# A change to a kernel

A Trainium2 kernel in raw Bass. Each change is traced through the code before it is run; then its result is given, and at the end why.

## The inputs

The reference program's inputs, by name, type and shape:

~~~text
x: float32 [625, 768]
src: int32 [10000]
dst: int32 [10000]
edge_type_4: int32 [10000]
L0_gnn_W1: float32 [4, 768, 768]
L0_gnn_root1: float32 [768, 768]
L0_gnn_b1: float32 [768]
L0_gnn_W2: float32 [4, 768, 768]
L0_gnn_root2: float32 [768, 768]
L0_gnn_b2: float32 [768]
L0_gnn_W3: float32 [4, 768, 768]
L0_gnn_root3: float32 [768, 768]
L0_gnn_b3: float32 [768]
L1_gnn_W1: float32 [768, 768]
L1_gnn_b1: float32 [768]
L1_gnn_W2: float32 [768, 768]
L1_gnn_b2: float32 [768]
L2_gnn_W1: float32 [768, 1024]
L2_gnn_a_src1: float32 [4, 256]
L2_gnn_a_dst1: float32 [4, 256]
L2_gnn_b1: float32 [1024]
L2_gnn_g1: float32 [1024]
L2_gnn_be1: float32 [1024]
L2_gnn_Wr1: float32 [768, 1024]
L2_gnn_br1: float32 [1024]
L2_gnn_W2: float32 [1024, 768]
L2_gnn_a_src2: float32 [1, 768]
L2_gnn_a_dst2: float32 [1, 768]
L2_gnn_b2: float32 [768]
L2_gnn_g2: float32 [768]
L2_gnn_be2: float32 [768]
L2_gnn_Wr2: float32 [1024, 768]
L2_gnn_br2: float32 [768]
L3_gnn_W1: float32 [768, 768]
L3_gnn_a_src1: float32 [8, 96]
L3_gnn_a_dst1: float32 [8, 96]
L3_gnn_b1: float32 [768]
L3_gnn_W2: float32 [768, 768]
L3_gnn_a_src2: float32 [1, 768]
L3_gnn_a_dst2: float32 [1, 768]
L3_gnn_b2: float32 [768]
~~~

## The kernel

This version passes the check below. Parts that the changes do not touch are left out, as marked.

~~~python
from contextlib import ExitStack
import concourse.bass as bass
from concourse import mybir
F32 = mybir.dt.float32
F32R = mybir.dt.float32r
BF16 = mybir.dt.bfloat16
FP16 = mybir.dt.float16
I32 = mybir.dt.int32
I16 = mybir.dt.int16
ALU = mybir.AluOpType
ACT = mybir.ActivationFunctionType
AX = mybir.AxisListType
N = 625
D = 768
E = 10000
BP = 125
NB = N // BP
KC = D // 128
HW = 384
NREL = 4
RLAYERS = 3
ET = E // BP
PAIRS = 2
BUCKETS = PAIRS * NB
BLOCK_TILES = 88
GROUP = BLOCK_TILES // 2
# ... lines 27 to 30 left out
BATCH = 8
BATCHES = ET // BATCH
DIGITS = 7
GROUP_WORDS = -(-GROUP // DIGITS)
# ... lines 35 to 37 left out
WRING = 10
OH_RING = 10
RAW = 5
# ... lines 41 to 48 left out
NC = N + 1
# ... lines 50 to 53 left out
HX = HW + 2
def gemm_chunks(k, pieces):
    return k * len(pieces)
WPITCH = HW + 2 * HEADS3
# ... lines 58 to 68 left out
        self.index = g.index + 1 if g else 0
# ... lines 70 to 150 left out
class Memory:
    def __init__(self, nc):
# ... lines 153 to 158 left out
        wh = 1536
        wl = wh + WRING * WPITCH * 4
# ... lines 161 to 172 left out
        self.wh, self.wl = self.wh_pads[:, :, 0:HW], self.wl_pads[:, :, 0:HW]
        self.raw = at("w_raw", [128, RAW, HW], F32, raw)
        self.xh = at("xT_hi", [128, KC, NX], F32R, x)
        self.xl = at("xT_lo", [128, KC, NX], F32R, x + 15072)
# ... lines 177 to 182 left out
        self.hh = at("h_hi", [128, 2, HX], F32R, h)
        self.hl = at("h_lo", [128, 2, HX], F32R, h + 3104)
# ... lines 185 to 193 left out
        self.init_cols = at("init_columns", [128, 512], BF16, ah + 47680)
        self.oh_src = at("onehot_src", [128, BLOCK_TILES, BP + 1], BF16, al)
# ... lines 196 to 214 left out
        self.word_i = edge("tile_words", [128, 3 * GROUP_WORDS + 1], I32, 3168)
# ... lines 216 to 237 left out
        self.before = at("strictly_before", [128, BP], BF16, tail + 3072)
        self.init_rows = at("init_rows", [128, BP], BF16, tail + 3328)
# ... lines 240 to 262 left out
        self.added_i = at("added_relation", [128, 1], I32, tail + 3712)
# ... lines 264 to 307 left out
def program(nc, x, src, dst, etype, weights, rgcn_bias, gcn_bias, vec, out):
    ctx = ExitStack()
    with ctx:
        nc.disable_value_cache = True
        mem = Memory(nc)
        ps = ctx.enter_context(nc.psum_tensor("psum", [128, 8 * 512], F32))
        def sem(name):
            return ctx.enter_context(nc.semaphore(name))
        consts_ready = sem("consts_ready")
# ... lines 317 to 320 left out
        edges_ready = sem("edges_ready")
        bounds_ready = sem("bounds_ready")
        key_steps = sem("key_steps")
# ... lines 324 to 329 stand in the diff
        columns_ready = sem("columns_ready")
        ranked = sem("ranked")
        same_ready = sem("same_ready")
# ... lines 333 to 338 left out
        place_ready = sem("place_ready")
        onehot_ready = sem("onehot_ready")
        onehot_used = sem("onehot_used")
        sweep_done = sem("sweep_done")
        sweep_read = sem("sweep_read")
# ... lines 344 to 347 left out
        early_root = sem("early_root")
        early_read = sem("early_read")
# ... lines 350 to 360 left out
        raw_loaded = [sem(f"raw_loaded{i}") for i in range(RAW)]
        w_hi_ready = sem("w_hi_ready")
        w_lo_ready = sem("w_lo_ready")
        w_used = sem("w_used")
# ... lines 365 to 367 left out
        xT_lo_ready = sem("xT_lo_ready")
# ... lines 369 to 390 left out
        UNITS = 2 * NB
# ... lines 392 to 396 left out
        TAIL = NC - 512
        SWEEPS = 3
        READS = NB + 2
        PER_SWEEP = NB
        MASK_HALVES = ((0, 3 * BP), (3 * BP, N))
        def bank(b, a=0, e=512, p=BP):
            return ps[0:p, b * 512 + a:b * 512 + e]
        def rows(t, m, a, e):
            return t[0:BP, m, a:e]
        def nodes(m):
            return slice(m * BP, (m + 1) * BP)
        def unit(k, m, i):
            return [(c, m) for c in range(i * (k // 2), (i + 1) * (k // 2))]
        def unit_out(t, u):
            return t[:, u[0][0]:u[-1][0] + 1, nodes(u[0][1])]
# ... lines 412 to 421 left out
        def ring_bank(u):
            return 5 + u % 2
# ... lines 424 to 430 stand in the diff
                out += [("fill", b), ("perms", b)]
                if 0 <= b - 2 < NB:
                    out.append(("turn", b - 2))
                if 0 <= b - 4 < NB:
                    out.append(("lower", b - 4))
            out += [("weights", 0, RAW), ("sorted",)]
            for s in range(SWEEPS):
                for t in range(GROUP):
# ... lines 439 to 444 stand in the diff
                        out.append(("odd", s - 1, (t - 14) // 5))
                out.append(("sweep", s))
                if s < SWEEPS - 1:
                    out.append(("root",) + roots.pop(0))
# ... lines 449 to 579 left out
        def _(sp):
# ... lines 581 to 586 left out
            def load(c, slot, first=False):
                if not first:
                    sp.wait_ge(w_lo_ready, c - RAW + 1)
# ... lines 590 to 618 left out
        def _(pool):
# ... lines 620 to 623 left out
            nc.gpsimd.memset(mem.before[:, :], 1.0).then_inc(consts_ready, 1)
            pool.wait_ge(consts_ready, 1)
            nc.gpsimd.affine_select(out=mem.ident[:, :], in_=mem.ident[:, :], compare_op=ALU.not_equal, fill=1.0,
                                    base=0, pattern=[[-1, 128]], channel_multiplier=1)
            nc.gpsimd.affine_select(out=mem.before[:, :], in_=mem.before[:, :], compare_op=ALU.is_gt, fill=0.0,
                                    base=0, pattern=[[1, BP]], channel_multiplier=-1).then_inc(consts_ready, 1)
# ... lines 630 to 638 left out
            nc.gpsimd.memset(mem.init_rows[0:2, :], -float(MIDDLE))
            nc.gpsimd.memset(mem.init_cols[0:2, :], 1.0).then_inc(consts_ready, 1)
            nc.gpsimd.iota(mem.tile_no[:, :, :], pattern=[[128 * GROUP, PAIRS], [128, GROUP_WORDS * DIGITS]], base=0,
                           channel_multiplier=0, allow_small_or_imprecise_dtypes=True)
            nc.gpsimd.memset(mem.lower[:, :, :], 128.0).then_inc(consts_ready, 1)
            pool.wait_ge(consts_ready, 4)
            nc.gpsimd.affine_select(out=mem.lower[:, :, :], in_=mem.lower[:, :, :], compare_op=ALU.is_gt, fill=0.0,
                                    base=0, pattern=[[1, BUCKETS], [-1, BUCKETS]], channel_multiplier=0
                                    ).then_inc(consts_ready, 1)
            pool.wait_ge(blocks_known, 1)
# ... lines 649 to 654 stand in the diff
                keyed[0] += 1
                ins.then_inc(key_steps, 1)
                pool.wait_ge(key_steps, keyed[0])
# ... lines 658 to 678 left out
            def place_tiles():
# ... lines 680 to 682 left out
                words = [mem.word_f[0:1, i * GROUP_WORDS:(i + 1) * GROUP_WORDS] for i in range(3)]
                both = mem.word_f[0:1, 0:PAIRS * GROUP_WORDS]
                pool.wait_ge(sizes_ready, 1)
                nc.gpsimd.tensor_scalar(mem.word_i[0:1, 3 * GROUP_WORDS:], swap, float(GROUP * (BP + 1)), None, ALU.mult)
# ... lines 687 to 695 left out
                place_step(nc.gpsimd.tensor_tensor(words[2], words[1], words[0], ALU.subtract))
                place_step(nc.gpsimd.tensor_scalar(words[2], words[2], swap, None, ALU.mult))
                place_step(nc.gpsimd.tensor_tensor(words[2], words[2], words[0], ALU.add))
                nc.gpsimd.tensor_scalar(mem.word_i[0:1, 0:3 * GROUP_WORDS], mem.word_f[0:1, :], 128.0, None, ALU.mult
                                        ).then_inc(place_ready, 1)
            place_tiles()
            def first_lower(a, e):
                for c in range(a, e):
                    pool.wait_ge(w_hi_ready, c + 1)
# ... lines 705 to 711 stand in the diff
                pool.wait_ge(raw_loaded[raw_slot], 16 * turn)
                pool.sem_inc(pool_turn, 1)
                nc.gpsimd.tensor_copy(mem.wh[:, slot, :], mem.raw[:, raw_slot, :]).then_inc(w_hi_ready, 1)
                pool.wait_ge(w_hi_ready, c + 1)
                nc.gpsimd.tensor_tensor(mem.wl[:, slot, :], mem.raw[:, raw_slot, :],
                                        mem.wh[:, slot, :].bitcast(F32), ALU.subtract).then_inc(w_lo_ready, 1)
            def split_loop(c0, c1):
                with pool.Fori(c0 // WRING, c1 // WRING) as i:
                    for j in range(WRING):
                        split(i * WRING + j, j, j % RAW, i * (WRING // RAW) + j // RAW + 1)
            def split_lo(c0, c1):
                for c in range(c0, c1):
                    pool.wait_ge(w_hi_ready, c + 1)
                    nc.gpsimd.tensor_tensor(mem.wl[:, c % WRING, :], mem.raw[:, c % RAW, :],
                                            mem.wh[:, c % WRING, :].bitcast(F32), ALU.subtract).then_inc(w_lo_ready, 1)
            pool.wait_ge(w_lo_ready, 2 * WRING)
            split_loop(2 * WRING, ACT_SPLITS)
# ... lines 729 to 814 left out
        def _(act):
# ... lines 816 to 821 left out
            act.wait_ge(consts_ready, 1)
# ... lines 823 to 825 left out
            def read_bank(m):
                nc.scalar.activation(mem.packed[0:BP, m, 0:512], bank(m), ACT.Copy).then_inc(sweep_read, 1)
            def read_tails(s):
                act.wait_ge(sweep_done, s + 1)
                act.wait_ge(decoded, s * PER_SWEEP)
                nc.scalar.activation(mem.packed[0:BP, 0:4, 512:NC],
                                     bank(5).rearrange("p (m n) -> p m n", m=4)[:, :, 0:TAIL], ACT.Copy
                                     ).then_inc(sweep_read, 1)
                nc.scalar.activation(mem.packed[0:BP, 4, 512:NC], bank(6, 0, TAIL), ACT.Copy).then_inc(sweep_read, 1)
            def read_odd(s, m):
                t = mem.snapped[0:BP, m % 2, :]
                act.wait_ge(sweep_read, s * READS + (m + 3 if s == SWEEPS - 1 else READS))
                nc.scalar.activation(t, mem.packed[0:BP, m, :], ACT.Copy, bias=SNAP, scale=1.0 / BASE
                                     ).then_inc(snapped, 1)
                act.wait_ge(snapped, s * NB + m + 1)
                if s < 2:
                    o = mem.cnt[0:BP, 2 * s + 1, m, :]
                else:
                    o = mem.odd[0:BP, m, :]
                nc.scalar.activation(o, t, ACT.Copy, bias=-SNAP).then_inc(odd_ready, 1)
            def root_out(f, m):
                act.wait_ge(early_root, f * NB + m + 1)
                nc.scalar.activation(mem.xn[0:BP, m, f * HW:(f + 1) * HW], bank(7, 0, HW), ACT.Copy
                                     ).then_inc(early_read, 1)
# ... lines 850 to 858 left out
            def first_split(a, e):
                for c in range(a, e):
                    act.wait_ge(raw_loaded[c % RAW], 16 * (c // RAW + 1))
                    if c >= WRING:
                        act.wait_ge(w_used, c - WRING + 1)
                    nc.scalar.activation(mem.wh[:, c % WRING, :], mem.raw[:, c % RAW, :], ACT.Copy
                                         ).then_inc(w_hi_ready, 1)
            def sources(tiles):
                act.wait_ge(negatives_ready, 1)
                at = MADE_BY_ACT.index(tiles[0])
                for i, (s, t) in enumerate(tiles):
                    n = s * GROUP + t
                    if at + i >= 4:
                        act.wait_ge(source_ready, at + i - 3)
                    nc.scalar.activation(mem.apart[:, (at + i) % 4, :], mem.iota[:, 0:BP], ACT.Abs, bias=mem.neg_src[:, n:n + 1]
                                         ).then_inc(apart_ready, 1)
                for i, (s, t) in enumerate(tiles):
                    n = s * GROUP + t
# ... lines 877 to 882 stand in the diff
                if step[0] == "turn":
                    turn_hi(0, KC, mem.xh, ACT.Copy, step[1])
                    if step[1] in (2, 4):
# ... lines 886 to 897 stand in the diff
                    read_tails(step[1])
                    for m in range(NB):
                        read_bank(m)
# ... lines 901 to 921 stand in the diff
                    nc.scalar.activation(mem.ctot[0:BP, :, :], mem.cnt[0:BP, 0, :, 0:N], ACT.Identity,
                                         bias=mem.offset[0:BP, 0:1]).then_inc(ctot_begun, 1)
# ... lines 924 to 927 left out
            def load_chunk(c):
# ... lines 929 to 931 left out
                if k == 0:
                    if n >= 2:
                        ends = [x for x, o in enumerate(PRE) if o[2] == LAYERS[o[0]].k - 1]
# ... lines 935 to 995 left out
            def split_hi(end):
                for c in range(chunks_split[0], min(end, NCHUNKS)):
                    act.wait_ge(raw_loaded[c % RAW], 16 * (c // RAW + 1))
                    act.wait_ge(w_used, c - WRING + 1)
# ... lines 1000 to 1002 left out
            def keep_row(h):
                act.wait_ge(row_sent, h + 1)
                a = row_col(Q0)
                nc.scalar.activation(kept_row(h), ps[0:BP, a:a + N], ACT.Copy, scale=1.0 - SLOPE).then_inc(row_kept, 1)
            def keep_columns(q, h):
# ... lines 1008 to 1012 left out
                nc.scalar.activation(kept_columns(h)[:, 4 * BP:N], ps[0:4, a + 512:a + 512 + BP], ACT.Copy).then_inc(cols_kept, 1)
            def keep_flat(q, h):
# ... lines 1015 to 1019 left out
                nc.scalar.activation(flat_row(h), ps[0:BP, a:a + N], ACT.Copy).then_inc(flat_kept, 1)
# ... lines 1021 to 1035 left out
            def feature_product(q, loads={}):
                n = len(q.pieces)
                for g, bank_ in enumerate(q.banks[0:NB * n]):
# ... lines 1039 to 1056 left out
                    if g == NB - 1:
                        act.wait_ge(al_turned, q.index + 1)
                        w, a = 2 * q.heads, row_col(q)
                        nc.scalar.activation(mem.al_T[0:w, 0:4 * BP], ps[0:w, a:a + 4 * BP], ACT.Copy)
                        nc.scalar.activation(mem.al_T[0:w, 4 * BP:N], ps[0:w, a + 512:a + 512 + BP], ACT.Copy).then_inc(al_copied, 1)
# ... lines 1062 to 1088 left out
            def out_scaled(q, u, dest):
                act.wait_ge(z_ready, (u if q.index == 0 else len(Q0.units) + u // 2) + 1)
# ... lines 1091 to 1097 left out
                nc.scalar.activation(dest, bank(q.out_bank(u), 0, width), ACT.Copy, scale=z).then_inc(part_read, 1)
            def turn_hi_unit(u0, k, dst_hi, n, banks):
                act.wait_ge(turned, u0 + n + 1)
                u = unit(k, n // 2, n % 2)
                nc.scalar.activation(unit_out(dst_hi, u), unit_in(turn_bank(n, banks), u), ACT.Copy).then_inc(xT_hi_ready, 1)
# ... lines 1103 to 1191 left out
            def turn_hi_x3(n):
# ... lines 1193 to 1195 left out
                nc.scalar.activation(unit_out(mem.xh, u), unit_in(X3_BANKS[n], u), ACT.Copy).then_inc(xT_hi_ready, 1)
# ... lines 1197 to 1233 left out
        def _(dve):
            steps = [0]
            def link(ins):
                steps[0] += 1
                ins.then_inc(vchain, 1)
                dve.wait_ge(vchain, steps[0])
            def turn_lo(u0, k, dst_hi, dst_lo, relu, m, banks=RING_BANKS):
                for i in range(2):
# ... lines 1242 to 1249 left out
                    ins.then_inc(xT_lo_ready, 1)
# ... lines 1251 to 1272 left out
            dve.wait_ge(consts_ready, 5)
# ... lines 1274 to 1328 left out
            def onehots(s, t):
# ... lines 1330 to 1335 left out
                nc.vector.tensor_scalar(mem.oh_dst[:, n % OH_RING, 0:N], mem.iota[:, 0:N], mem.dst_pair[:, s, t:t + 1],
                                        None, ALU.is_equal).then_inc(onehot_ready, 1)
            def decode(s, m):
                dve.wait_ge(odd_ready, s * NB + m + 1)
                v = mem.packed[0:BP, m, :]
                if s < PAIRS:
                    nc.vector.scalar_tensor_tensor(mem.cnt[0:BP, 2 * s, m, :], mem.cnt[0:BP, 2 * s + 1, m, :], -float(BASE), v,
                                                   ALU.mult, ALU.add).then_inc(decoded, 1)
                else:
                    e, o = mem.even[0:BP, m % 2, :], mem.odd[0:BP, m, :]
                    link(nc.vector.scalar_tensor_tensor(e, o, -float(BASE), v, ALU.mult, ALU.add))
                    for t, at in ((e, added[0]), (o, added[0] + 1)):
                        c = mem.cnt[0:BP, bass.ds(at, 1), m, :].rearrange("p a n -> p (a n)")
                        ins = nc.vector.scalar_tensor_tensor(c, t, 2.0 * MIDDLE, c, ALU.add, ALU.add)
                    ins.then_inc(decoded, 1)
            added = []
            def weights_lo(a, e):
                if a == WRING:
                    dve.wait_ge(w_lo_ready, WRING)
                for c in range(a, e):
                    dve.wait_ge(w_hi_ready, c + 1)
                    nc.vector.tensor_tensor(mem.wl[:, c % WRING, :], mem.raw[:, c % RAW, :],
                                            mem.wh[:, c % WRING, :].bitcast(F32), ALU.subtract).then_inc(w_lo_ready, 1)
            dve.wait_ge(iota_ready, 1)
            for step in plan:
                if step[0] == "fill":
                    fill(step[1])
                elif step[0] == "sorted":
                    sorted_edges()
                    dve.wait_ge(consts_ready, 6)
# ... lines 1366 to 1376 left out
                elif step[0] == "odd":
                    decode(*step[1:])
            def h_lo(i, m, u, scale=None):
                dve.wait_ge(h_hi_ready, i + 1)
                q, slot = span(m), i % 2
                o, p, h = mem.hl[0:q, slot, 0:HW], bank(ring_bank(u), 0, HW, q), mem.hh[0:q, slot, 0:HW].bitcast(F32)
# ... lines 1383 to 1387 left out
            dve.wait_ge(decoded, PAIRS * PER_SWEEP)
            link(nc.vector.tensor_reduce(mem.row_sum[0:BP, :], mem.cnt[0:BP, :, :, N].rearrange("p r m -> p m r"),
                                         AX.X, ALU.add))
            for j in range(2):
                ins = nc.vector.scalar_tensor_tensor(mem.flag[0:BP, j, :], mem.row_sum[0:BP, :], float(EXACT - NREL * MIDDLE),
# ... lines 1393 to 1404 stand in the diff
                    for j in range(2):
                        nc.vector.tensor_copy(t[:, :, N + j:N + j + 1], t[:, :, bass.ds(chosen[j], 1)].bitcast(F32)
                                              ).then_inc(extra_ready, 1)
            def rows_over():
                dve.wait_ge(top_done, 1)
                link(nc.vector.tensor_reduce(mem.top[0:BP, :],
                                             bank(7, 128, 128 + 2 * BP).rearrange("p (j n) -> p j n", j=2),
                                             AX.X, ALU.max))
                nc.vector.tensor_scalar(mem.top_i[0:1, 0:1], mem.top[0:1, 0:1], -1.0, 0.0, ALU.add, ALU.max)
                nc.vector.tensor_scalar(mem.differ[0:1, 1:2], mem.top[0:1, 1:2], 1.0, -1.0, ALU.max, ALU.mult)
                nc.vector.tensor_tensor(mem.differ[0:BP, 0:1], mem.top[0:BP, 0:1], mem.top[0:BP, 1:2], ALU.add)
                link(nc.vector.tensor_scalar(mem.pick[0:BP, :, BP:BP + 1], mem.node[0:BP, 0, :].unsqueeze(2),
                                             mem.top[0:BP, 0:1], None, ALU.is_equal))
                nc.vector.tensor_scalar(mem.top_i[0:1, 1:2], mem.differ[0:1, 1:2], float(N), None, ALU.add)
                link(nc.vector.tensor_scalar(mem.differ[0:BP, 0:1], mem.differ[0:BP, 0:1], float(N + 1), None,
                                             ALU.not_equal))
                nc.vector.tensor_scalar(mem.pick[0:BP, :, BP + 1:BX], mem.node[0:BP, 1, :].unsqueeze(2),
                                        mem.top[0:BP, 1:2], mem.differ[0:BP, 0:1], ALU.is_equal, ALU.mult
                                        ).then_inc(picks_ready, 1)
                link(nc.vector.tensor_scalar(mem.keep[:, :], mem.node[:, 0, 0:1], float(BP), None, ALU.is_le))
                dve.wait_ge(picks_ready, 1)
# ... lines 1426 to 1431 stand in the diff
                nc.vector.tensor_copy(mem.degs[0:BP, r, :], raw)
                link(nc.vector.tensor_scalar(mem.inv[0:BP, r, :], raw, 1.0, None, ALU.max))
# ... lines 1434 to 1448 left out
            def counts_lo(r, m):
                dve.wait_ge(adj_ready, r * NB + m + 1)
                nc.vector.scalar_tensor_tensor(mem.cnt_lo[0:BP, r % 2, m, :], mem.cnt[0:BP, r, m, :],
                                               mem.offset[0:BP, r // 2:r // 2 + 1], mem.adj[r][0:BP, m, :].bitcast(F32),
                                               ALU.add, ALU.subtract).then_inc(counts_lo_ready, 1)
# ... lines 1454 to 1484 left out
            def relation_sum(l, f, r, m):
# ... lines 1486 to 1491 left out
                elif l == 0:
                    dve.wait_ge(early_read, 2 * NB)
# ... lines 1494 to 1568 left out
            def scores_split(i):
                q = LAYERS[i]
                w, first = 2 * q.heads, q.chunk % WRING
                s = mem.sums[i][:, :, :, :].rearrange("p k s h -> p k (s h)")
                n = min(q.k, WRING - first)
# ... lines 1574 to 1581 left out
            def beside(l, f, i):
                for c in PRE_SLOTS.get((l, f, i), []):
                    score_weights(c)
                r, s = i // NB, i % NB
# ... lines 1586 to 1596 stand in the diff
                        add_counts(i // NB, i % NB)
                    if s == NB - 1:
                        over_rows(2 * r, mem.adj[r], 0, 512)
# ... lines 1600 to 1654 left out
            dve.wait_ge(xT_lo_ready, 2 * UNITS)
            extra_columns()
            for l in range(1, RLAYERS):
# ... lines 1658 to 1663 left out
                if l < RLAYERS - 1:
                    in_steps((lambda m: root_sum(l, 1, m), 0),
                             (lo(l * UNITS + UNITS, relu=True, banks=WIDE_BANKS), 1))
                    dve.wait_ge(xT_lo_ready, (l + 2) * UNITS)
# ... lines 1668 to 1674 left out
            dve.wait_ge(xT_lo_ready, T_L1)
# ... lines 1676 to 1679 left out
            def masks(n):
                m, half = n // 2, n % 2
# ... lines 1682 to 1701 left out
            for layer in range(2):
                for f in range(2):
# ... lines 1704 to 1713 left out
                    elif layer == 0:
                        in_steps((lambda m: gcn_sums(0, 1, m, mem.bias1[0:BP, 0, HW:D]), 0),
                                 (lo(T_L1, relu=True), 2))
                        dve.wait_ge(xT_lo_ready, T_L1 + UNITS)
# ... lines 1718 to 1729 left out
            def scores_begin(q):
# ... lines 1731 to 1735 left out
                dve.wait_ge(al_ready, q.index + 1)
# ... lines 1737 to 1881 left out
            def q1_stat(b, half):
                dve.wait_ge(part_read, Q1.unit0 + 2 * b + half + 1)
# ... lines 1884 to 1931 left out
            def turn_lo_x3(n):
# ... lines 1933 to 1935 left out
                nc.vector.tensor_tensor(unit_out(mem.xl, u), unit_in(X3_BANKS[n], u), unit_out(mem.xh, u).bitcast(F32),
                                        ALU.subtract).then_inc(xT_lo_ready, 1)
# ... lines 1938 to 1958 left out
            def last_half(b, half):
                dve.wait_ge(part_done, Q3.unit0 + 2 * b + half + 1)
# ... lines 1961 to 1985 left out
        def _(pe):
            def of(t):
                return lambda m, c: t[0:BP, m, c * 128:(c + 1) * 128]
            def turn(k, column, u0, m, banks=RING_BANKS):
                for i in range(2):
                    q = 2 * m + i
                    used = [p for p in range(q) if turn_bank(p, banks) == turn_bank(q, banks)]
                    if used:
                        pe.wait_ge(xT_lo_ready, u0 + used[-1] + 1)
# ... lines 1995 to 1999 left out
            def gemm_block(o, xh, xl, m, k, c, static, width, stop, owed=False, cols=nodes):
                for j in range(k):
                    if m == 0:
                        pe.wait_ge(w_lo_ready, c + (j + 1))
                    slot = (static + j) % WRING
                    h, l, wh, wl = xh[:, j, cols(m)], xl[:, j, cols(m)], mem.wh_pads[:, slot, 0:width], mem.wl_pads[:, slot, 0:width]
                    ins = nc.tensor.matmul(o, h, wl, start=(j == 0), stop=False, skip_group_check=True)
                    if owed and j == 0:
                        ins.then_inc(w_used, 1)
                    nc.tensor.matmul(o, l, wh, start=False, stop=False, skip_group_check=True)
                    ins = nc.tensor.matmul(o, h, wh, start=False, stop=stop and j == k - 1, skip_group_check=True)
                    if m == NB - 1 and j < k - 1:
                        ins.then_inc(w_used, 1)
                return ins
            def aggregate(counts, s, slot, i, after_gemm, free=None, width=HW):
                pe.wait_ge(h_lo_ready, i + 1)
                p = span(s)
                for m in range(NB):
# ... lines 2018 to 2021 left out
                    if after_gemm and m == 0:
                        ins.then_inc(w_used, 1)
                    ins = nc.tensor.matmul(o, a, mem.hh[0:p, slot, 0:width], start=False, stop=(s == NB - 1),
                                           skip_group_check=True)
# ... lines 2026 to 2032 left out
            def agg1(layer, f, s, after_gemm):
                n = f * NB + s
                i = H_L1 + layer * 2 * NB + n
                if layer == 0 and n == 0:
                    pe.wait_ge(xT_lo_ready, T_L1)
# ... lines 2038 to 2040 left out
            def count_blocks():
                pe.wait_ge(consts_ready, 2)
# ... lines 2043 to 2045 left out
                for h in range(PAIRS):
                    ins = nc.tensor.matmul(bank(1 + h, 0, NB * ET), mem.before[0:BP, :],
                                           mem.inside[0:BP, h * NB:(h + 1) * NB, :].rearrange("p b t -> p (b t)"),
                                           start=True, stop=False, skip_group_check=True)
# ... lines 2050 to 2053 left out
                for b in range(BUCKETS):
                    ins = nc.tensor.matmul(bank(1 + b // NB, b % NB * ET, (b % NB + 1) * ET),
                                           mem.col_sums[0:ET, b:b + 1].to_broadcast([ET, BP]),
                                           mem.before[0:ET, 0:ET], start=False, stop=True, skip_group_check=True)
                ins.then_inc(ranked, 1)
            def permute(b):
                pe.wait_ge(perm_ready, b + 1)
                for c in range(BATCH):
                    ins = nc.tensor.matmul(bank(0, 0, 2 * BLOCK_TILES, 128), mem.perm[0:BP, b % 2, :, c],
                                           mem.goal[0:BP, b % 2, :, :, c].rearrange("p k w -> p (k w)"),
# ... lines 2064 to 2096 stand in the diff
                v = pe.snap(place, donate=True, min_val=0, max_val=128 * (NB - 1))
# ... lines 2098 to 2107 stand in the diff
                ins.then_inc(sweep_done if t == GROUP - 1 else onehot_used, 1)
            count_blocks()
# ... lines 2110 to 2128 stand in the diff
                for j in range(2):
                    ins = nc.tensor.matmul(bank(7, 128 + j * BP, 128 + (j + 1) * BP),
# ... lines 2131 to 2136 stand in the diff
                else:
                    pe.wait_ge(over_read, n)
                over_piece(counts, n, a, e)
# ... lines 2140 to 2148 left out
            def root(l, f, m):
                u = f * HALF + H_UNITS + m
                k0 = f * (L0_CHUNKS // 2) + NREL * KC
                wait_bank(l, u)
                gemm_block(bank(ring_bank(u), 0, HW), mem.xh, mem.xl, m, KC, l * L0_CHUNKS + k0, k0, HW, True
# ... lines 2154 to 2168 left out
            def product(l, f, i):
# ... lines 2170 to 2172 left out
                if l == 1 and f == 0 and i < 2:
                    pe.wait_ge(xT_lo_ready, UNITS + 2 * (i + 1))
# ... lines 2175 to 2177 left out
                gemm_block(bank(ring_bank(u), 0, HW, span(s)), mem.xh, mem.xl, s, KC, l * L0_CHUNKS + k0, k0, HW, True,
                           owed=(i == 0 and l + f != 1), cols=nodes_x).then_inc(h_done, 1)
            def agg(l, f, i):
# ... lines 2181 to 2186 left out
                if l == 0 and f == 0 and i == 0:
                    pe.wait_ge(sweep_read, SWEEPS * READS)
                if l and f == 0 and i == 0:
                    pe.wait_ge(xT_lo_ready, (l + 1) * UNITS)
                aggregate(mem.adj[r], s, n % 2, l * H_LAYER + n, s == NB - 2,
                          l * OUT_L + f * H_UNITS + (r - 1) * NB if n or l else None, HX if l + f == 0 else HW)
# ... lines 2193 to 2200 stand in the diff
                            over(2 * r + 1, counts_of(r), 512, NC)
                    if i:
                        agg(l, f, i - 1)
                    elif l == 0 and f == 1:
# ... lines 2205 to 2220 left out
            def turn_out(l):
                def stage(m):
                    pe.wait_ge(root_read, (l - 1) * 2 * NB + NB + m + 1)
                    turn(KC, of(mem.xn), l * UNITS + UNITS, m, WIDE_BANKS)
                    if m == NB - 2:
                        pe.wait_ge(xT_lo_ready, l * UNITS + UNITS + 2)
# ... lines 2227 to 2233 left out
            def gcn_product(layer, f, s):
# ... lines 2235 to 2237 left out
                elif layer:
                    pe.wait_ge(xT_lo_ready, T_L1 + UNITS)
                else:
                    pe.wait_ge(root_read, (RLAYERS - 1) * 2 * NB - 1 + n)
                if layer == 0 and f == 0:
                    pe.wait_ge(xT_lo_ready, T_L1 - UNITS + 2 * (s + 1))
# ... lines 2244 to 2246 left out
                gemm_block(bank(ring_bank(n), 0, HW, span(s)), mem.xh, mem.xl, s, KC, c, c, HW, True,
                           owed=(layer == 0 and n == 0), cols=nodes_x).then_inc(h_done, 1)
# ... lines 2249 to 2266 left out
            def mask_row(n):
                m, half = n // 2, n % 2
# ... lines 2269 to 2289 left out
            owed = [False]
            def first_piece(q, xh, xl, u0, m):
                pe.wait_ge(xT_lo_ready, u0 + (NB + m + 1 if q.index == 3 else 2 * (m + 1)))
# ... lines 2293 to 2299 left out
                if m == 0:
                    pe.wait_ge(wa_ready, q.index + 1)
                width = HW + 2 * q.heads
                gemm_block(bank(q.banks[m], 0, width), xh, xl, m, q.k, q.chunk, q.chunk, width, True).then_inc(gemm_done, 1)
                owed[0] = m == NB - 1
            def chunk_block(q, xh, xl, piece, j, m):
# ... lines 2306 to 2308 left out
                if m == 0:
                    pe.wait_ge(w_lo_ready, c + 1)
                wh, wl = mem.wh[:, slot, 0:width], mem.wl[:, slot, 0:width]
# ... lines 2312 to 2316 left out
                if owed[0]:
                    ins.then_inc(w_used, 1)
# ... lines 2319 to 2324 left out
                elif m == NB - 1:
                    ins.then_inc(w_used, 1)
            def residual_unit(q, xh, xl, i):
# ... lines 2328 to 2331 left out
                gemm_block(bank(q.banks[g], 0, width), xh, xl, m, q.k, c, c, width, True, owed=owed[0]).then_inc(gemm_done, 1)
                owed[0] = m == NB - 1
            def turn_scores(q):
                pe.wait_ge(al_split, q.index + 1)
# ... lines 2336 to 2343 left out
            def send_row(q, h):
                if h == 0:
                    pe.wait_ge(al_copied, q.index + 1)
# ... lines 2347 to 2391 left out
            def sum_unit(q, j, u):
# ... lines 2393 to 2396 left out
                for k in range(NB):
# ... lines 2398 to 2402 left out
                    if owed[0]:
                        ins.then_inc(w_used, 1)
                        owed[0] = False
                return ins
            def sum_tile(q, j, between=None):
# ... lines 2408 to 2411 left out
                if j == 0:
                    pe.wait_ge(gemm_read, q.gemm0 + NB * len(q.pieces))
                    if q.loops:
                        pe.wait_ge(feat_biased, NB * (q.index + 1))
                if q.index == 3 and j == 0:
                    for k in range(NB):
                        pe.wait_ge(tile_ready, made_by_vector(q, 0, k))
                        for u in range(2):
                            a, width = q.units[u]
                            ins = nc.tensor.matmul(bank(q.out_bank(u), 0, width), source_tile(q, 0, k)[:, nodes(0)],
                                                   feat_flat(q, k, a, a + width), start=(k == 0), stop=(k == NB - 1),
                                                   skip_group_check=True)
# ... lines 2424 to 2629 left out
~~~

## The check

Each version is built for the chip and then run in the instruction-level simulator with its race detector on. The run must end, and the outputs must be finite and agree with the reference within bounds. A version can fail by a data race, a semaphore race, a deadlock, NaN or inf, wrong values, a read of memory that it has not written, or a refusal by the build. The simulator fills memory that was never written with NaN and refuses most reads of bytes that still belong to an earlier tile.

## Change 1, to the kernel above

~~~diff
--- before.py
+++ after.py
@@ -324,6 +324,7 @@
         keys_ready = sem("keys_ready")
         negatives_ready = sem("negatives_ready")
         apart_ready = sem("apart_ready")
+        sources_copied = sem("sources_copied")
         source_ready = sem("source_ready")
         blocks_known = sem("blocks_known")
         columns_counted = sem("columns_counted")
@@ -424,7 +425,9 @@
         ROOTS_AFTER = ((8, 17, 26, 35), (14, 24, 34), (22,))
         ACT_SOURCES = {4 * i: [(0, 4 * i + 11), (1, 4 * i + 3), (1, 4 * i + 5)] for i in range(9)}
         MADE_BY_ACT = [n for i in sorted(ACT_SOURCES) for n in ACT_SOURCES[i]]
-        WEIGHTS_AFTER = {(0, 4): (RAW, RAW + 1), (1, 10): (WRING, 15)}
+        WEIGHTS_AFTER = {(0, 4): (RAW, RAW + 1), (0, 27): (RAW + 1, WRING), (1, 10): (WRING, 12), (1, 25): (12, 15)}
+        COPY_AFTER = {(1, 15): (0, 11), (1, 25): (11, 22), (1, 36): (22, 33), (1, GROUP - 1): (33, GROUP)}
+        COPIES = [a for a, _ in COPY_AFTER.values()]
         def adjacency_plan():
             out, roots = [], [(f, m) for f in range(2) for m in range(NB)]
             for b in range(BATCHES):
@@ -439,6 +442,8 @@
                     out.append(("tile", s, t))
                     if (s, t) in WEIGHTS_AFTER:
                         out.append(("weights",) + WEIGHTS_AFTER[s, t])
+                    if (s, t) in COPY_AFTER:
+                        out.append(("copy",) + COPY_AFTER[s, t])
                     if t in ROOTS_AFTER[s]:
                         out.append(("root",) + roots.pop(0))
                     if s and t >= 14 and t % 5 == 4 and (t - 14) // 5 < NB:
@@ -649,6 +654,7 @@
             nc.gpsimd.memset(mem.init_cols[0:1, :], float(BASE))
             nc.gpsimd.memset(mem.pick[:, :, :].bitcast(F32), 0.0)
             nc.gpsimd.memset(mem.dinv[:, :], 0.0)
+            nc.gpsimd.memset(mem.oh_src[:, :, BP:BP + 1], 0.0)
             nc.gpsimd.memset(mem.oh_dst[:, :, N:NC], 1.0).then_inc(consts_ready, 1)
             keyed = [0]
             def key_step(ins):
@@ -705,7 +711,6 @@
                     pool.wait_ge(w_lo_ready, c)
                     nc.gpsimd.tensor_tensor(mem.wl[:, c % WRING, :], mem.raw[:, c % RAW, :],
                                             mem.wh[:, c % WRING, :].bitcast(F32), ALU.subtract).then_inc(w_lo_ready, 1)
-            first_lower(RAW + 1, WRING)
             first_lower(15, 2 * WRING)
             def split(c, slot, raw_slot, turn):
                 pool.wait_ge(w_used, c - WRING + 1)
@@ -877,6 +882,19 @@
                     act.wait_ge(apart_ready, at + i + 1)
                     nc.scalar.activation(mem.oh_src[:, n, 0:BP], mem.apart[:, (at + i) % 4, :], ACT.Relu,
                                          bias=mem.s_val[:, n:n + 1], scale=mem.neg_val[:, n:n + 1]).then_inc(source_ready, 1)
+            def copy_sources(a, e):
+                act.wait_ge(onehot_ready, GROUP + e)
+                act.wait_ge(source_ready, len(MADE_BY_ACT))
+                flat = mem.oh_src[:, :, :].rearrange("p t n -> p (t n)")
+                if not copied:
+                    act.wait_ge(consts_ready, 6)
+                    act.wait_ge(sweep_done, 1)
+                    act.wait_ge(place_ready, 1)
+                    copied.append(act.value_load(mem.word_i[0:1, 3 * GROUP_WORDS:], min_val=0, max_val=GROUP * (BP + 1)))
+                nc.scalar.activation(flat[:, a * (BP + 1):e * (BP + 1)],
+                                     flat[:, bass.ds(copied[0] + a * (BP + 1), (e - a) * (BP + 1))], ACT.Copy
+                                     ).then_inc(sources_copied, 1)
+            copied = []
             FIRST_SPLITS = {(0, 4): (10, 15), (1, 0): (15, 16), (1, 4): (16, 2 * WRING)}
             last_sweep = None
             for step in plan:
@@ -886,12 +904,14 @@
                         first_split((step[1] - 2) // 2 * RAW, step[1] // 2 * RAW)
                 elif step[0] == "tile" and step[1] == 0 and step[2] in ACT_SOURCES:
                     sources(ACT_SOURCES[step[2]])
+                elif step[0] == "copy":
+                    copy_sources(*step[1:])
                 elif step[0] == "root":
                     root_out(*step[1:])
                     if step[1:] in FIRST_SPLITS:
                         first_split(*FIRST_SPLITS[step[1:]])
                     if last_sweep is not None:
-                        for m in range(2, NB):
+                        for m in range(NB):
                             read_odd(last_sweep, m)
                         last_sweep = None
                 elif step[0] == "sweep":
@@ -901,21 +921,21 @@
                         if step[1] == SWEEPS - 1 and m == 0:
                             read_odd(step[1], m)
                     if step[1] < SWEEPS - 1:
-                        read_odd(step[1], 0)
-                        read_odd(step[1], 1)
                         last_sweep = step[1]
             def counts_cast(r, m):
                 act.wait_ge(decoded, (SWEEPS - 1) * PER_SWEEP + m + 1)
                 p = span(m)
                 nc.scalar.activation(mem.adj[r][0:p, m, :], mem.cnt[0:p, r, m, :], ACT.Identity,
                                      bias=mem.offset[0:p, r // 2:r // 2 + 1]).then_inc(adj_ready, 1)
-            counts_cast(0, 0)
+            read_odd(SWEEPS - 1, 1)
             for i in range(H_LAYER):
                 h_hi(i, i % NB, i)
                 if i < 4:
-                    for m in ((1,), (2, 3), (4,), ())[i]:
+                    counts_cast(0, i)
+                    for m in ((2,), (3, 4), (), ())[i]:
                         read_odd(SWEEPS - 1, m)
-                    counts_cast(0, i + 1)
+                    if i == 3:
+                        counts_cast(0, NB - 1)
                 elif i < 4 + (NREL - 1) * NB:
                     counts_cast(1 + (i - 4) // NB, (i - 4) % NB)
                 if i == NB - 1:
@@ -1393,12 +1413,6 @@
                                                      mem.node[0:BP, j, :], ALU.is_ge, ALU.mult)
             link(ins)
             nc.vector.tensor_reduce(mem.cand[0:BP, :], mem.flag[0:BP, :, :], AX.X, ALU.max).then_inc(cand_ready, 1)
-            dve.wait_ge(sweep_done, SWEEPS)
-            for t, v in ((mem.hh, 1.0), (mem.hl, 0.0)):
-                ins = nc.vector.memset(t[:, :, HW:HX].bitcast(F32), v)
-            link(ins)
-            added.append(dve.value_load(mem.added_i[0:1, 0:1], min_val=0, max_val=2))
-            decode(SWEEPS - 1, 0)
             chosen = []
             def extra_columns():
                 for t in (mem.xh, mem.xl):
@@ -1426,6 +1440,13 @@
                 for j in range(2):
                     chosen.append(dve.value_load(mem.top_i[0:1, j:j + 1], min_val=0, max_val=N - 1))
                 extra_columns()
+            added.append(dve.value_load(mem.added_i[0:1, 0:1], min_val=0, max_val=2))
+            rows_over()
+            dve.wait_ge(sweep_done, SWEEPS)
+            for t, v in ((mem.hh, 1.0), (mem.hl, 0.0)):
+                ins = nc.vector.memset(t[:, :, HW:HX].bitcast(F32), v)
+            link(ins)
+            decode(SWEEPS - 1, 0)
             def inverse_degrees(r):
                 dve.wait_ge(out_done, (r + 1) * NB)
                 raw = ps[0:BP, 0:NB * 512].rearrange("p (m n) -> p m n", m=NB)[:, :, HW]
@@ -1586,11 +1607,9 @@
                 if l == 0 and f == 0:
                     if i < 4:
                         decode(SWEEPS - 1, i + 1)
-                    if i == 1:
-                        rows_over()
+                        counts_lo(0, i)
                     if i == 3:
-                        for m in range(NB):
-                            counts_lo(0, m)
+                        counts_lo(0, NB - 1)
                     if 4 <= i < 4 + (NREL - 1) * NB:
                         counts_lo(1 + (i - 4) // NB, (i - 4) % NB)
                     if i >= NB:
@@ -2064,33 +2083,52 @@
                                            start=(b + c == 0), stop=(b == BATCHES - 1 and c == BATCH - 1),
                                            skip_group_check=True)
                 ins.then_inc(sorted_done if b == BATCHES - 1 else perm_used, 1)
-            def early(f, m):
-                pe.wait_ge(early_read, f * NB + m)
-                gemm_block(bank(7, 0, HW), mem.xh, mem.xl, m, KC, f * KC, f * KC, HW, True, owed=(f == 1 and m == 0)
-                           ).then_inc(early_root, 1)
-            def begin_sweep(s):
-                pe.wait_ge(onehot_ready, s * GROUP + 1)
-                pe.wait_ge(consts_ready, 6)
-                if s == 0:
-                    pe.wait_ge(xT_lo_ready, UNITS)
-                for i, b in enumerate((5, 6, 0, 1, 2, 3, 4)):
-                    if s:
-                        pe.wait_ge(sweep_read, (s - 1) * READS + i + 1)
-                    w = TAIL if b == 6 else 512
-                    nc.tensor.matmul(bank(b, 0, w), mem.init_rows[0:2, :], mem.init_cols[0:2, 0:w], start=True, stop=False,
-                                     skip_group_check=True)
-            words, half = [], []
-            def load_words():
-                pe.wait_ge(place_ready, 1)
+            words = []
+            def load_words(n):
                 a = len(words)
                 words.extend(nc.values_load_multi_w_load_instructions(
-                    mem.word_i[0:1, a:a + GROUP_WORDS], engines=[mybir.EngineType.PE], min_val=0,
+                    mem.word_i[0:1, a:a + n], engines=[mybir.EngineType.PE], min_val=0,
                     max_val=512 * (8 ** DIGITS - 1) // 7)[1])
-                if len(words) == 3 * GROUP_WORDS:
-                    half.append(pe.value_load(mem.word_i[0:1, 3 * GROUP_WORDS:], min_val=0, max_val=GROUP * (BP + 1)))
+            def early(f, m, load):
+                pe.wait_ge(early_read, f * NB + m)
+                o = bank(7, 0, HW)
+                for j in range(KC):
+                    c = f * KC + j
+                    if m == 0:
+                        pe.wait_ge(w_lo_ready, c + 1)
+                    h, l, wh, wl = mem.xh[:, j, nodes(m)], mem.xl[:, j, nodes(m)], mem.wh[:, c % WRING, :], mem.wl[:, c % WRING, :]
+                    ins = nc.tensor.matmul(o, h, wl, start=(j == 0), stop=False, skip_group_check=True)
+                    if f == 1 and m == 0 and j == 0:
+                        ins.then_inc(w_used, 1)
+                    if load:
+                        load_words(2 if j == 0 else 1)
+                    nc.tensor.matmul(o, l, wh, start=False, stop=False, skip_group_check=True)
+                    ins = nc.tensor.matmul(o, h, wh, start=False, stop=(j == KC - 1), skip_group_check=True)
+                    if m == NB - 1 and j < KC - 1:
+                        ins.then_inc(w_used, 1)
+                ins.then_inc(early_root, 1)
+            def begin_bank(b):
+                w = TAIL if b == 6 else 512
+                nc.tensor.matmul(bank(b, 0, w), mem.init_rows[0:2, :], mem.init_cols[0:2, 0:w], start=True, stop=False,
+                                 skip_group_check=True)
+            def begin_first():
+                pe.wait_ge(place_ready, 1)
+                load_words(GROUP_WORDS)
+                pe.wait_ge(consts_ready, 6)
+                pe.wait_ge(xT_lo_ready, UNITS)
+                for b in (5, 6, 1, 2, 3, 4):
+                    begin_bank(b)
+                pe.wait_ge(onehot_ready, 1)
+                begin_bank(0)
+            def begin_sweep(s):
+                for i, b in enumerate((5, 6, 0, 1, 2, 3, 4)):
+                    pe.wait_ge(sweep_read, (s - 1) * READS + i + 1)
+                    begin_bank(b)
             def tile_sums(s, t):
-                if t == 0:
+                if t == 0 and s:
                     begin_sweep(s)
+                elif t == 0:
+                    begin_first()
                 n = s * GROUP + t
                 place, word, k = pe.alloc_register(f"place{n}"), words[s * GROUP_WORDS + t // DIGITS], t % DIGITS
                 pe.reg_alu(place, word >> 3 * k if k else word, 896, ALU.bitwise_and)
@@ -2098,10 +2136,9 @@
                 pe.wait_ge(onehot_ready, n + 1)
                 if (s, t) in MADE_BY_ACT:
                     pe.wait_ge(source_ready, MADE_BY_ACT.index((s, t)) + 1)
-                if s < PAIRS:
-                    sources = mem.oh_src[:, n, 0:BP]
-                else:
-                    sources = mem.oh_src[:, :, :].rearrange("p t n -> p (t n)")[:, bass.ds(half[0] + t * (BP + 1), BP)]
+                if s == PAIRS and t in COPIES:
+                    pe.wait_ge(sources_copied, COPIES.index(t) + 1)
+                sources = mem.oh_src[:, n if s < PAIRS else t, 0:BP]
                 for w, o in ((0, ps[0:BP, bass.ds(v * 4, 512)]), (512, ps[0:BP, bass.ds(v + NB * 512, TAIL)])):
                     ins = nc.tensor.matmul(o, sources, mem.oh_dst[:, n % OH_RING, w:w + 512 if w == 0 else NC],
                                            start=False, stop=(t == GROUP - 1), skip_group_check=True)
@@ -2110,19 +2147,14 @@
             for step in plan:
                 if step[0] == "perms":
                     permute(step[1])
-                    if step[1] == BATCHES - 2:
-                        load_words()
                 elif step[0] == "turn":
                     if step[1] == 0:
                         pe.wait_ge(x_loaded, 16)
                     turn(KC, of(mem.xn), 0, step[1])
                 elif step[0] == "root":
-                    early(*step[1:])
+                    early(*step[1:], step[1:] in ((0, 1), (1, 1)))
                 elif step[0] == "tile":
                     tile_sums(*step[1:])
-                    if step[1] < SWEEPS - 1 and step[2] == 20:
-                        load_words()
-            pe.wait_ge(sweep_read, (SWEEPS - 1) * READS + 2)
             def broadcast_rows():
                 pe.wait_ge(cand_ready, 1)
                 pe.wait_ge(early_read, 2 * NB)
@@ -2131,6 +2163,8 @@
                                            mem.cand[0:BP, j:j + 1].to_broadcast([BP, BP]), mem.ident[0:BP, 0:BP],
                                            start=True, stop=True)
                 ins.then_inc(top_done, 1)
+            broadcast_rows()
+            pe.wait_ge(sweep_read, (SWEEPS - 1) * READS + 2)
             def over(n, counts, a, e):
                 if n == 0:
                     pe.wait_ge(picks_ready, 1)
@@ -2193,8 +2227,6 @@
             def relations(l, f, first=0):
                 for i in range(first, H_UNITS):
                     product(l, f, i)
-                    if l == 0 and f == 0 and i == 0:
-                        broadcast_rows()
                     if l == 0 and i % NB == 0 and i + f:
                         r = (f * H_UNITS + i) // NB - 1
                         if r < NREL:
~~~

### Trace

1. The hunks, in order.
 - New semaphore `sources_copied`.
 - Plan tables: `WEIGHTS_AFTER` gains (0,27) and splits (1,10)/(1,25). `COPY_AFTER` and `COPIES` are new, and the plan emits "copy" steps.
 - Pool: memset of `oh_src[:, :, BP:BP+1]` (column 125 of 88 tiles) before the sixth `consts_ready` increment. `first_lower(RAW+1, WRING)` is removed.
 - ACT: `copy_sources` copies `oh_src` in place. The `read_odd` and `counts_cast` orders move.
 - DVE: value_load, `rows_over()`, memsets of `hh`/`hl` and `decode(2,0)` are reordered. `counts_lo` is spread over the trips.
 - PE: `load_words(n)` moves into `early`, `begin_first` replaces `begin_sweep(0)`, and sweep 2 reads `oh_src[:, t]` after `sources_copied`. `broadcast_rows` moves up.

2. Low weights. Before, DVE made chunks 5 (RAW) and 10..14, and Pool made 6..9 and 15..19. Now DVE makes 5, 6..9 at (0,27), 10..11 at (1,10) and 12..14 at (1,25); Pool makes 15..19. `w_lo_ready` has two writers. Pool's `first_lower(15, 20)` has `pool.wait_ge(w_lo_ready, c)`, so 15 is needed before its first increment, and all 15 earlier ones are DVE's. DVE's `if a == WRING: wait_ge(w_lo_ready, WRING)` holds at a = 10, its own count. For a = 12 no wait is needed. Pool adds nothing until 15. No semaphore race.

3. Does the timing of raw slots deadlock? The SP load of c waits `w_lo_ready >= c - RAW + 1`: raw 10..14 need lo 6..10. ACT `FIRST_SPLITS[(0,4)] = (10,15)` runs after the fifth root of sweep 0. `ROOTS_AFTER` is (8,17,26,35), plus one root after sweep 0, so (0,4) is that last one. `first_split` of 10..13 needs lo 6..9, made by DVE at (0,4) and (0,27), independent of this ACT step. c = 14 needs raw 14, thus lo >= 10: the fifth item of 5..9 gives count 10, also from (0,27). `w_used` for 10..14 needs chunks 0..4 used. Chunks 0..2 increment at m = 4 of f = 0 for j < 5, and `KC` is 6, so j = 0..4 give five. Chunk 14 needs `w_used` 5. Good.
 Split (1,0) takes chunk 15: raw 15 needs lo 11, made at (1,10) by DVE, and `w_used` 6 from `early(1,0)` j = 0, which is kept. Sweep 1 roots fall after t = 14, 24, 34, then after the sweep. So (1,0) is the first at t = 14, after (1,10). Chunks 10..11 need `w_hi`, from the ACT (0,4) step. Lo 11 arrives at c = 10. Closed.
 Split (1,4) takes 16..19. Plan roots: four plus one in sweep 0, three plus one in sweep 1, one at (2,22). So (1,4) is at sweep 2. Raw 16..19 need lo 12..15; lo 15 comes from DVE at (1,25). Fine.
 `early(1,0)` waits `w_lo_ready >= 12` for c = 11: done at (1,10), before t = 14. `early(0,0)` at (0,8) needs lo 1..6: count 6 comes from chunk 5 at (0,4). Good.

4. `copy_sources` dependencies. (1,15) gives (0,11): ACT waits `onehot_ready >= 44+11 = 55`. Tile (1,15) is 59, so DVE has passed 55 provided its ring wait clears. DVE onehots wait `onehot_used` for n-10 or so. `source_ready >= 27`: `MADE_BY_ACT` has 9*3 = 27 entries, issued in sweep 0 at t up to 32. Fine. `sweep_done >= 1` is given by PE at the end of sweep 0. ACT has read sweep 0 out before this step. The last copy at (1,43) waits 88 and follows the DVE onehot of 87, before "sweep" 1. DVE tile 87 needs PE use of earlier tiles only. No cycle.

5. Is the in-place copy a hazard? Destination is tiles a..e-1; source is at `copied[0] + a*126`, with swap either 0 or 44*126 = 5544. With swap 0 source equals destination; with 5544 it is tiles 44+a..44+e-1. No partial overlap. Who reads tiles 0..43? PE in sweep 0, ordered by `sweep_done >= 1`. Who reads 44..87? PE in sweep 1, only reads. Who writes 44..87? DVE, closed by `onehot_ready` 44+e if that increment is the last of both writes for a tile, and ACT's own, closed by `source_ready` 27. The race detector sees a dynamic address by its actual value. The omitted `onehots` lines 1330–1335 hold the DVE source write; in-order completion on the engine covers it, since ACT/DVE queues are strict FIFO.
 Does the copy read column 125? Yes, and the new Pool memset covers 88 columns, waited by `consts_ready` 6. Before this no one wrote it.

6. Does that memset hit something else's bytes? `oh_src` is at `al`, size 88*126*2 = 22176 bytes. Pool memsets after `blocks_known >= 1`. Neighbours there: `pick`, `dinv`, `oh_dst`. Could early sort buffers overlap `al`? The lines are left out. The 125 columns of each tile get written by onehots after sorting, and `pick`/`oh_dst` have the same placement in time. The memset is on all 128 partitions; the copy uses all 128, while `apart` and `iota` are also full. DVE full-width writes are not visible, but the old `ps` read used `oh_src[:, n, 0:BP]` with 128 partitions, so all are written.
 Is the memset against DVE onehot writes to disjoint bytes? Column 125 against 0..124 is disjoint. Against ACT, the same.

7. The `consts_ready` wait of 6: Pool's increments count memset, select, init_cols, tile_no/lower, select, then oh_dst = 6. The wait for 4 precedes 5, in agreement.

8. Register load: `act.value_load` reads `word_i[0:1, last]`. Its writer is the Pool `tensor_scalar` without an increment; the later one carries `place_ready`. Pool is in order per core, partition 0 on one core; ACT waits `place_ready >= 1`. The old PE load relied on the same increment. `act` had no earlier wait, now it does.

9. PE words. `GROUP_WORDS` = ceil(44/7) = 7. `begin_first` loads 7. `early(0,1)` loads 2+1*5 = 7; `early(1,1)` another 7; total 21 = 3*7. (0,1) is at (0,17), before sweep 1; (1,1) is the second root of sweep 1 at t = 24, before sweep 2. `load_words` takes a = len(words). Right. Slot `c % WRING`: f = 1, c = 6..11 gives 6..9, 0, 1, equal to the old static form. `owed` increments `w_used` at j = 0 of (1,0), kept.
 Weights in `early` now use `mem.wh`, 384 wide, as before with HW. Nothing changes.

10. `begin_first` versus PSUM use: bank 0 held `permute` results; it waits `onehot_ready` 1, which follows the sorted read. Banks 1,2 held `count_blocks`, read for the ranks; `place_ready` follows `blocks_known` and sizes, but is DVE's read of banks 1,2 (`ranked`) done? PE has executed `perms` for all batches, each waiting `perm_ready`, which derive from ranks. Banks 5,6 hold turn transposes: `xT_lo_ready >= UNITS` closes. Banks 3,4 may hold something in lines 2043–2053; `place_ready` derives from those counts.

11. `read_odd` order. `snapped[m % 2]` is same-engine. ACT waits in `read_odd`: for s < 2, m + READS. `decoded`: the next `read_tails(s)` waits s*5, with DVE's "odd" steps at t = 14+5k of sweep s. ACT `read_odd` for m 0..4 now follows the root after the sweep. Does `last_sweep` fire at the root after the same sweep? "sweep" s then "root", so yes at once for s = 0, 1. In sweep 2, `decode(1, m)` is at t = 14..34. Fine. The waits on `snapped` are s*5+m+1: in order.
 Sweep 2: `read_odd(2,0)` inside, then 1 before `h_hi(0)`, 2 after `counts_cast(0,0)`, 3,4 at i = 1. `cnt` chosen relation: decode(2,m) adds in place; `odd[m]` is indexed by m.

12. Deadlock question at the finish: DVE runs `rows_over()` waiting `top_done`, before `decode(2,0)`. PE `broadcast_rows` waits `cand_ready` and `early_read >= 10`, the latter from ACT `root_out(1,4)`, in sweep 2. `cand_ready` needs DVE `decoded >= 10`, its own. PE has finished the sweep. No cycle.
 `rows_over` uses `mem.top`, `differ`, `keep`; `extra_columns` writes `xh[:, :, N..]` and increments `extra_ready`. `xh` columns N, N+1 are not read by roots. Do `mem.pick`, `differ` alias sweep buffers such as `packed` or `oh_src`? Previously `rows_over` ran after `h_hi(1)`, now while sweep 2 may run. `pick` is memset by Pool before the sweeps, so it likely does not alias. `added_i` was loaded after `sweep_done` SWEEPS; its producer is in omitted DVE lines.
 `cnt` row flags use column N of r = 0..3 before the added decode, as before.

13. `hh`/`hl` memsets still wait `sweep_done 3`. `counts_lo(0,i)` waits `adj_ready` i+1; `counts_cast(0,i)` follows `h_hi(i)` and waits `decoded` 10+i+1. DVE at i: `decode(i+1)` then `counts_lo(0,i)`. Decode i+1 needs `odd_ready` 10+i+2: ACT gives 2 before `h_hi(0)`, the third after `counts_cast(0,0)`, 4 and 5 after `counts_cast(0,1)`, which needs decode 1 at DVE i = 0. DVE i = 0 `h_lo` needs `h_hi(0)`, before. DVE i = 1: decode 2 needs odd 3, given after `counts_cast(0,0)`. No cycle.
 PE's `over` for r = 0 waits come after `adj_ready`. `even[m % 2]` is DVE only. `h_hi(0)` on ACT needs PE `product(0)`.

14. Weighing: the riskiest new access is the in-place copy, closed by `sweep_done >= 1`, `onehot_ready`, `source_ready` and the column memset. PE on sweep 2 t = 0, 11, 22, 33 waits `sources_copied` 1..4: matches `COPIES`. The forecast is a pass, with a remainder for aliases in the layout left out.

Verdict before the run: it passes the check (chance of passing: 77 in 100).

### Result

The version passed the check.

## Why change 1 passed

A near version read memory that it had not written, or went out of bounds:

~~~text
RuntimeError: Attempt to read data for sbuf tensor onehot_src_76 (id: 33) accessed memory that's partially uninitialized
~~~

From that version to this one:

~~~diff
--- before.py
+++ after.py
@@ -655,4 +655,5 @@
             nc.gpsimd.memset(mem.pick[:, :, :].bitcast(F32), 0.0)
             nc.gpsimd.memset(mem.dinv[:, :], 0.0)
+            nc.gpsimd.memset(mem.oh_src[:, :, BP:BP + 1], 0.0)
             nc.gpsimd.memset(mem.oh_dst[:, :, N:NC], 1.0).then_inc(consts_ready, 1)
             keyed = [0]
@@ -887,4 +888,5 @@
                 flat = mem.oh_src[:, :, :].rearrange("p t n -> p (t n)")
                 if not copied:
+                    act.wait_ge(consts_ready, 6)
                     act.wait_ge(sweep_done, 1)
                     act.wait_ge(place_ready, 1)
~~~

The likeliest break is the flat copy in `copy_sources`. It reads whole 126-column tiles, `(e - a) * (BP + 1)` elements, while the one printed one-hot builder, `sources` on ACT, writes only `mem.oh_src[:, n, 0:BP]` and the PE reads only 0:BP. Column 125 had no printed writer and no reader in the passing kernel, whose dynamic slice was also `BP` wide.

The near version lacked the `oh_src[:, :, BP:BP + 1]` memset and ended with "sbuf tensor onehot_src_76 ... partially uninitialized", which fits this column. Here Pool zeroes it in all 88 tiles. The following `oh_dst` memset on the same queue carries the sixth `consts_ready` increment, and ACT waits for 6 before the first copy. The wait alone was not run. `sweep_done >= 1` also stands behind it, because `begin_first` on the PE waits for `consts_ready` 6.

The overwrite of tiles 0..43 is safe because ACT waits for `sweep_done` 1, the end of their only other use. The source is either the same range or 5544 elements further on, and `onehot_ready` and `source_ready` cover its makers. Sweep 2 waits for `sources_copied` at t = 0, 11, 22, 33.

The deciding rule, that most reads, this flat copy's included, must find every byte written, comes from the check and the message.

On a chip. No chip run of this version is shown, and a pass in the simulator leaves that open.

The trace in hindsight. The forecast was right. Step 5 decided it, with step 7 recounting the six increments. Step 11 is false in "for s < 2, m + READS": the wait is `s * READS + READS`, 7 for sweep 0 and 14 for sweep 1, with no m. Step 12 is false in "now while sweep 2 may run": `rows_over` begins with a wait for `top_done`, which the PE raises in `broadcast_rows` after every sweep-2 tile. Step 3 is false in "Chunks 0..2 increment at m = 4": with `j < KC - 1` the chunks that increment `w_used` there are 0..4, the five that the same step then counts. None of these changes the verdict. Steps 5, 6, 10, 12 and 13 lean on left-out lines: the rest of `onehots`, the memory layout, the users of banks 3 and 4, the producer of `added_i`, and the waits of `product`. The pass settles those doubts for the simulator only.

To carry over. When per-tile accesses are replaced by one flat copy across a padded buffer, check who writes the pad columns and which wait orders that write before the copy.
